# A change to a kernel

A Trainium2 kernel in Tile for eight cores. Each change is traced through the code before it is run; then its result is given, and at the end why.

## The inputs

From the reference program:

~~~python
kernel_name = 'mk_adaln_d1_jaxref_r8_065c93'
~~~

The reference program's inputs, by name, type and shape, before any split over the cores:

~~~text
L0_attn_hidden_states: bfloat16 [4, 1024, 128]
L0_attn_q_a: bfloat16 [16, 128, 64]
L0_attn_q_b: bfloat16 [16, 64, 8]
L0_attn_k_a: bfloat16 [16, 128, 64]
L0_attn_k_b: bfloat16 [16, 64, 8]
L0_attn_v_w: bfloat16 [128, 128]
L0_attn_v_b: bfloat16 [128]
L0_attn_o_w: bfloat16 [128, 128]
L0_attn_o_b: bfloat16 [128]
L0_ffn_gate_w: bfloat16 [128, 8]
L0_ffn_bias: bfloat16 [8]
L0_ffn_up_w: bfloat16 [8, 128, 512]
L0_ffn_up_b: bfloat16 [8, 512]
L0_ffn_down_w: bfloat16 [8, 512, 128]
L0_ffn_down_b: bfloat16 [8, 128]
L0_ffn_sw_up: bfloat16 [128, 512]
L0_ffn_sb_up: bfloat16 [512]
L0_ffn_sw_down: bfloat16 [512, 128]
L0_ffn_sb_down: bfloat16 [128]
L0_c: bfloat16 [4, 128]
L0_wmod: bfloat16 [128, 768]
~~~

## The kernel

This version passes the check below.

~~~python
import numpy as np
import concourse.bass as bass
import concourse.tile as tile
from concourse import mybir
BF = mybir.dt.bfloat16
F32 = mybir.dt.float32
I32 = mybir.dt.int32
AF = mybir.ActivationFunctionType
OP = mybir.AluOpType
AX = mybir.AxisListType
ET = mybir.EngineType
P = 128
H = 16
NE = 8
SCALE = float(1.0 / np.sqrt(8.0))
def input_shard_spec():
    return {
        "L0_attn_hidden_states": (("core_a", "core_b"), None, None),
        "L0_c": (("core_a", "core_b"), None),
    }
def bank_kinds(hf):
    kinds = []
    if hf == 1:
        for s in range(4):
            for jp in range(2):
                kinds.append([(s, 2 * jp, 2, 0, 256, 0, False)])
    b = 4 * hf
    for jp in range(2):
        kinds.append([(b, 2 * jp, 2, 0, 256, 0, True)])
    for jp in range(2):
        kinds.append([(b + 1, 2 * jp, 2, 64, 192, 0, True), (b + 3, 2 * jp, 2, 192, 64, 384, True)])
    kinds.append([(b + 2, 0, 4, 128, 128, 0, True)])
    return kinds
def kernel(tc, ins, outs):
    nc = tc.nc
    I = {k[3:]: v for k, v in ins.items()}
    out = outs[0]
    pid = nc.partition_id()
    par = nc.snap(pid % 2, min_val=0, max_val=1)
    mask_np = np.zeros((2, P, 64), np.float32)
    for c in range(2):
        for j in range(64):
            mask_np[c, : 4 * (j // 2) + 2 * c + j % 2 + 1, j] = 1.0
    mask_d = nc.inline_tensor(mask_np, name="maskc")
    with (
        tc.tile_pool(name="const", bufs=1) as cp,
        tc.tile_pool(name="work", bufs=2) as wp,
        tc.tile_pool(name="pt", bufs=4) as ptp,
        tc.tile_pool(name="small", bufs=4) as sp,
        tc.tile_pool(name="ps3", bufs=1, space=bass.MemoryType.PSUM) as ps3,
        tc.tile_pool(name="ps2", bufs=1, space=bass.MemoryType.PSUM) as ps2,
        tc.tile_pool(name="psY", bufs=2, space=bass.MemoryType.PSUM) as psY,
        tc.tile_pool(name="psM", bufs=1, space=bass.MemoryType.PSUM) as psM,
    ):
        def t3():
            return ps3.tile([P, 3, 512], F32, name="S3", tag="S3")
        def t2():
            return ps2.tile([P, 2, 512], F32, name="S2", tag="S2")
        def tY():
            return psY.tile([P, 512], F32, name="Y", tag="Y")
        def tM(shape=(P, 512), dt=F32):
            return psM.tile(list(shape), dt, name="M", tag="M")
        x_sb = cp.tile([P, 2, 4, P], BF, name="x_sb")
        xv = I["attn_hidden_states"][0].rearrange("(f p i) d -> f p i d", f=2, i=4)
        nc.sync.dma_start(out=x_sb[:, 0], in_=xv[0])
        c_col = cp.tile([P, 1], BF, name="c_col")
        nc.scalar.dma_start(out=c_col[:], in_=I["c"].rearrange("o k -> k o"))
        wmod = cp.tile([P, 768], BF, name="wmod")
        nc.scalar.dma_start(out=wmod[:], in_=I["wmod"][:, :])
        qa = cp.tile([P, H, 64], BF, name="qa")
        ka = cp.tile([P, H, 64], BF, name="ka")
        nc.sync.dma_start(out=ka[:], in_=I["attn_k_a"].rearrange("h d r -> d h r"))
        qb = cp.tile([P, 8, 16], BF, name="qb")
        kb = cp.tile([P, 8, 16], BF, name="kb")
        nc.vector.memset(kb[:], 0.0)
        nc.vector.memset(qb[:], 0.0)
        for (t_, nm) in ((kb, "attn_k_b"), (qb, "attn_q_b")):
            v_ = I[nm].rearrange("(p two) r e -> two r p e", two=2)
            for h2 in range(2):
                nc.gpsimd.dma_start(out=t_[64 * h2:64 * h2 + 64, :, 8 * h2:8 * h2 + 8], in_=v_[h2])
        nc.sync.dma_start(out=qa[:], in_=I["attn_q_a"].rearrange("h d r -> d h r"))
        ident = cp.tile([P, P], BF, name="ident")
        nc.gpsimd.memset(ident[:], 0.0)
        nc.gpsimd.affine_select(out=ident[:], in_=ident[:], compare_op=OP.not_equal, fill=1.0, base=0, pattern=[[-1, P]], channel_multiplier=1)
        vaug = [cp.tile([P, 4, H, 32], BF, name=f"vaug{f}") for f in range(2)]
        nc.gpsimd.memset(vaug[0][:], 1.0)
        vw = cp.tile([P, P], BF, name="vw")
        nc.sync.dma_start(out=vw[:], in_=I["attn_v_w"][:, :])
        mask = cp.tile([P, 64], BF, name="mask")
        nc.gpsimd.dma_start(out=mask[:], in_=mask_d[bass.ds(par, 1)].rearrange("o p j -> p (o j)"))
        nc.gpsimd.memset(vaug[1][:], 1.0)
        nc.sync.dma_start(out=x_sb[:, 1], in_=xv[1])
        ow = cp.tile([P, P], BF, name="ow")
        nc.sync.dma_start(out=ow[:], in_=I["attn_o_w"][:, :])
        vb_col = cp.tile([P, 1], BF, name="vb_col")
        nc.sync.dma_start(out=vb_col[:], in_=I["attn_v_b"].rearrange("(k o) -> k o", o=1))
        ob_col = cp.tile([P, 1], BF, name="ob_col")
        nc.sync.dma_start(out=ob_col[:], in_=I["attn_o_b"].rearrange("(k o) -> k o", o=1))
        gate_w = cp.tile([P, NE], BF, name="gate_w")
        nc.sync.dma_start(out=gate_w[:], in_=I["ffn_gate_w"][:, :])
        gbias_row = cp.tile([1, NE], BF, name="gbias_row")
        nc.sync.dma_start(out=gbias_row[:], in_=I["ffn_bias"].rearrange("(o e) -> o e", o=1))
        upw = cp.tile([P, NE + 1, 512], BF, name="upw")
        dnw = cp.tile([P, NE + 1, 4, P], BF, name="dnw")
        nc.sync.dma_start(out=upw[:, NE], in_=I["ffn_sw_up"][:, :])
        nc.sync.dma_start(out=dnw[:, NE], in_=I["ffn_sw_down"].rearrange("(p c) d -> p c d", c=4))
        upb = cp.tile([P, NE + 1, 4], BF, name="upb")
        nc.sync.dma_start(out=upb[:, 0:NE], in_=I["ffn_up_b"].rearrange("e (p c) -> p e c", c=4))
        nc.sync.dma_start(out=upb[:, NE], in_=I["ffn_sb_up"].rearrange("(p c) -> p c", c=4))
        dnb = cp.tile([1, NE + 1, 2, P], BF, name="dnb")
        for i in range(2):
            nc.sync.dma_start(out=dnb[:, 0:NE, i], in_=I["ffn_down_b"].rearrange("(o e) d -> o e d", o=1))
            nc.sync.dma_start(out=dnb[:, NE, i], in_=I["ffn_sb_down"].rearrange("(o d) -> o d", o=1))
        for e in range(0, NE, 2):
            nc.sync.dma_start(out=upw[:, e:e + 2], in_=I["ffn_up_w"][e:e + 2].rearrange("e d i -> d e i"))
            nc.sync.dma_start(out=dnw[:, e:e + 2], in_=I["ffn_down_w"][e:e + 2].rearrange("e (p c) d -> p e c d", c=4))
        ones = cp.tile([P, P], BF, name="ones")
        nc.vector.memset(ones[:], 1.0)
        silu = sp.tile([P, 1], F32, name="silu")
        nc.scalar.activation(silu[:], c_col[:], AF.Tanh, scale=0.5)
        nc.vector.tensor_scalar(silu[:], silu[:], 0.5, 0.5, OP.mult, OP.add)
        nc.vector.tensor_tensor(silu[:], silu[:], c_col[:], OP.mult)
        silu3 = cp.tile([P, 3], BF, name="silu3")
        for k in range(3):
            nc.vector.tensor_copy(silu3[:, k:k + 1], silu[:])
            if k < 2:
                nc.vector.tensor_tensor(silu[:], silu[:], silu3[:, k:k + 1], OP.subtract)
        mod_ps = tY()
        for k in range(6):
            nc.tensor.matmul(mod_ps[:, 3 * k:3 * k + 3], wmod[:, 128 * k:128 * k + 128], silu3[:], start=True, stop=True)
        mod = cp.tile([P, 6], F32, name="mod")
        nc.vector.tensor_reduce(mod[:], mod_ps[:, 0:18].rearrange("p (k t) -> p k t", t=3), AX.X, OP.add)
        cap1 = cp.tile([P, 2], F32, name="cap1")
        nc.vector.tensor_scalar_add(cap1[:], mod[:, 1:5:3], 1.0)
        def rsqrt(v, n):
            y = sp.tile([P, n], F32, name="rsq")
            t = sp.tile([P, n], F32, name="rsqt")
            nc.vector.tensor_scalar(y[:].bitcast(I32), v.bitcast(I32), 1, -1, OP.logical_shift_right, OP.bitwise_xor)
            nc.vector.tensor_scalar_add_int(y[:].bitcast(I32), y[:].bitcast(I32), 0x5F3759DF + 1)
            for _ in range(3):
                nc.vector.scalar_tensor_tensor(t[:], y[:], -0.5, y[:], OP.mult, OP.mult)
                nc.vector.tensor_tensor(t[:], t[:], v, OP.mult)
                nc.vector.scalar_tensor_tensor(y[:], t[:], 1.5, y[:], OP.add, OP.mult)
            return y
        def layernorm(src, n, dst):
            mv = sp.tile([P, n, 2], F32, name="mv")
            for s in range(n):
                st = sp.tile([P, 6], F32, name="st")
                nc.vector.bn_stats(st[:], src[:, s])
                nc.vector.bn_aggr(mv[:, s], st[:])
            ve = sp.tile([P, n], F32, name="ve")
            nc.vector.tensor_scalar_add(ve[:], mv[:, :, 1], 1e-5)
            r = rsqrt(ve[:], n)
            for s in range(n):
                nc.vector.tensor_scalar(dst[:, s], src[:, s], mv[:, s, 0:1], r[:, s:s + 1], OP.subtract, OP.mult)
        Wk = cp.tile([P, P], BF, name="Wk")
        Wq = cp.tile([P, 4, P], BF, name="Wq")
        nc.vector.memset(Wq[:], 0.0)
        def combine(a_, b_, pt, which):
            tp = pt.bitcast(BF) if False else pt
            for pr in range(8):
                nc.tensor.transpose(tp[:, pr], a_[:, 2 * pr:2 * pr + 2].rearrange("d h r -> d (h r)"), ident[:])
            aT = wp.tile([P, 8, P], BF, name="aT")
            nc.vector.tensor_copy(aT[:], tp[:])
            w_ps = tY()
            for pr in range(8):
                nc.tensor.matmul(w_ps[:, 16 * pr:16 * pr + 16], aT[:, pr], b_[:, pr], start=True, stop=True)
            if which == "k":
                nc.vector.tensor_copy(Wk[:], w_ps[:, 0:P])
            else:
                for j in range(4):
                    nc.vector.tensor_copy(
                        Wq[:, j].rearrange("d (i jj e) -> d i jj e", i=4, jj=4)[:, :, j],
                        w_ps[:, 0:P].rearrange("d (i jj e) -> d i jj e", i=4, jj=4)[:, :, j],
                    )
        hT = cp.tile([P, 1024], BF, name="hT")
        kT = [cp.tile([P, 512], BF, name=f"kT{f}") for f in range(2)]
        qT = [cp.tile([P, 4, 256], BF, name=f"qT{f}") for f in range(2)]
        vwT = cp.tile([P, P], BF, name="vwT")
        def prep(f):
            xh = cp.tile([P, 4, P], BF, name=f"xh{f}")
            layernorm(x_sb[:, f], 4, xh)
            yield
            tp = tM((P, 4, P), BF)
            for s in range(4):
                nc.tensor.transpose(tp[:, s], xh[:, s], ident[:])
            nc.vector.tensor_scalar(
                hT[:, 512 * f:512 * f + 512].rearrange("d (p i) -> d i p", i=4),
                tp[:], cap1[:, 0:1], mod[:, 0:1], OP.mult, OP.add)
            yield
            ps = tM()
            nc.tensor.matmul(ps[:], Wk[:], hT[:, 512 * f:512 * f + 512], start=True, stop=True)
            nc.vector.tensor_copy(kT[f][:], ps[:])
            yield
            own = hT[:, 512 * f:512 * f + 512].rearrange("d (p c i) -> d c p i", c=2, i=2)
            for jp in range(2):
                ps = tM()
                for jj in range(2):
                    nc.tensor.matmul(ps[:, 256 * jj:256 * jj + 256], Wq[:, 2 * jp + jj], own[:, bass.ds(par, 1)].rearrange("d c p i -> d (c p) i"), start=True, stop=True)
                nc.vector.tensor_copy(qT[f][:, 2 * jp:2 * jp + 2].rearrange("p j q -> p (j q)"), ps[:])
                yield
            ps = tM()
            for s in range(4):
                nc.tensor.matmul(ps[:, 128 * s:128 * s + 128], hT[:, 512 * f + 128 * s:512 * f + 128 * s + 128], vwT[:], start=True, stop=True)
            nc.vector.tensor_copy(vaug[f][:, :, :, 0:8], ps[:].rearrange("p (s h e) -> p s h e", s=4, h=H))
            yield
        p0 = prep(0)
        next(p0)
        combine(ka, kb, ps3.tile([P, 8, P], BF, name="tpk", tag="S3"), "k")
        combine(qa, qb, ps2.tile([P, 8, P], BF, name="tpq", tag="S2"), "q")
        tv = tY()
        tvb = psY.tile([P, P], BF, name="tvb", tag="Y")
        nc.tensor.transpose(tvb[:], vw[:], ident[:])
        nc.vector.tensor_copy(vwT[:], tvb[:])
        for _ in p0:
            pass
        gg = cp.tile([P, 2], F32, name="gg")
        owgT = cp.tile([P, P], BF, name="owgT")
        brow = cp.tile([1, 2, P], BF, name="brow")
        gb_bc = cp.tile([P, P], F32, name="gb_bc")
        def late_consts():
            sgn = sp.tile([P, 2], F32, name="sgn")
            m2 = mod[:, 2:6:3]
            nc.vector.scalar_tensor_tensor(gg[:], m2, -1.0, m2, OP.mult, OP.max)
            nc.vector.tensor_scalar(sgn[:], m2, 0.0, 2.0, OP.is_ge, OP.mult)
            nc.vector.tensor_scalar_add(sgn[:], sgn[:], -1.0)
            nc.vector.scalar_tensor_tensor(gg[:], gg[:], 0.25, sgn[:], OP.max, OP.mult)
            owg = cp.tile([P, P], BF, name="owg")
            nc.vector.tensor_scalar(owg[:], ow[:], gg[:, 0:1], None, OP.mult)
            obg = cp.tile([P, 1], BF, name="obg")
            nc.vector.tensor_tensor(obg[:], ob_col[:], gg[:, 0:1], OP.mult)
            dgb = cp.tile([P, P], BF, name="dgb")
            nc.vector.tensor_scalar(dgb[:], ident[:], gg[:, 1:2], None, OP.mult)
            tp = tM((P, P), BF)
            nc.tensor.transpose(tp[:], owg[:], ident[:])
            nc.vector.tensor_copy(owgT[:], tp[:])
            yield
            ps = tM()
            nc.tensor.matmul(ps[0:1, 0:P], vb_col[:], owgT[:], start=True, stop=False)
            nc.tensor.matmul(ps[0:1, 0:P], obg[:], ident[:], start=False, stop=True)
            nc.vector.tensor_copy(brow[:, 0], ps[0:1, 0:P])
            nc.vector.tensor_copy(brow[:, 1], ps[0:1, 0:P])
            yield
            ps = tM()
            nc.tensor.matmul(ps[:, 0:P], ones[:], dgb[:], start=True, stop=True)
            nc.vector.tensor_copy(gb_bc[:], ps[:, 0:P])
            yield
        Zall = cp.tile([P, 2, 2, H], F32, name="Zall")
        x1 = [cp.tile([P, 2, P], F32, name=f"x1{f}") for f in range(2)]
        h2T = [cp.tile([P, 2, P], BF, name=f"h2T{f}") for f in range(2)]
        wgt = [cp.tile([P, 2, NE], F32, name=f"wgt{f}") for f in range(2)]
        Ytiles = {}
        def chain(f):
            yT = wp.tile([P, 4, 256], BF, name="yT")
            for jp in range(2):
                nc.vector.tensor_copy(yT[:, 2 * jp:2 * jp + 2].rearrange("p j q -> p (j q)"), Ytiles[f][jp][:])
            yield
            yn = tM((P, 2, 4, P), BF)
            for i2 in range(2):
                for j in range(4):
                    nc.tensor.transpose(yn[:, i2, j], yT[:, j, i2:256:2], ident[:])
            ynr = yn[:].rearrange("p t j (i e) -> p t j i e", e=32)
            Z = Zall[:, f].rearrange("p t (i j) -> p t j i", j=4)
            rz = sp.tile([P, 2, 4, 4], F32, name="rz")
            ynat = wp.tile([P, 2, H, 8], BF, name="ynat")
            for t in range(2):
                nc.vector.tensor_copy(Z[:, t], ynr[:, t, :, :, 8])
                nc.vector.reciprocal(rz[:, t], Z[:, t])
                nc.vector.tensor_tensor(
                    ynat[:, t].rearrange("p (i j) e -> p j i e", j=4), ynr[:, t, :, :, 0:8],
                    rz[:, t].unsqueeze(3).to_broadcast([P, 4, 4, 8]), OP.mult)
            yield
            tp = tM((P, 2, P), BF)
            for t in range(2):
                nc.tensor.transpose(tp[:, t], ynat[:, t].rearrange("p h e -> p (h e)"), ident[:])
            ynT = wp.tile([P, 2, P], BF, name="ynT")
            nc.vector.tensor_copy(ynT[:], tp[:])
            yield
            o_ps = tM()
            nc.tensor.matmul(o_ps[:, 0:256], ones[0:1, :], brow[:].rearrange("o i d -> o (i d)"), start=True, stop=False, skip_group_check=True)
            for t in range(2):
                nc.tensor.matmul(o_ps[:, 128 * t:128 * t + 128], ynT[:, t], owgT[:], start=False, stop=(t == 1), skip_group_check=True)
            nc.vector.tensor_tensor(
                x1[f][:], o_ps[:, 0:256].rearrange("p (i d) -> p i d", i=2),
                x_sb[:, f].rearrange("p (c i) d -> p c i d", c=2)[:, bass.ds(par, 1)].rearrange("p c i d -> p (c i) d"), OP.add)
            xh2 = wp.tile([P, 2, P], BF, name="xh2")
            layernorm(x1[f], 2, xh2)
            yield
            tp = tM((P, 2, P), BF)
            for t in range(2):
                nc.tensor.transpose(tp[:, t], xh2[:, t], ident[:])
            nc.vector.tensor_scalar(h2T[f][:], tp[:], cap1[:, 1:2], mod[:, 3:4], OP.mult, OP.add)
            yield
            g_ps = tM()
            for t in range(2):
                nc.tensor.matmul(g_ps[:, 8 * t:8 * t + 8], h2T[f][:, t], gate_w[:], start=True, stop=False)
                nc.tensor.matmul(g_ps[:, 8 * t:8 * t + 8], ones[0:1, :], gbias_row[:], start=False, stop=True)
            sc = sp.tile([P, 2, NE], F32, name="sc")
            nc.scalar.activation(sc[:], g_ps[:, 0:16].rearrange("p (i e) -> p i e", i=2), AF.Tanh, scale=0.5)
            nc.vector.tensor_scalar(sc[:], sc[:], 0.5, 0.5, OP.mult, OP.add)
            m8 = sp.tile([P, 2, 8], F32, name="m8")
            for t in range(2):
                nc.vector.max(m8[:, t], sc[:, t])
            den = sp.tile([P, 2], F32, name="den")
            nc.vector.scalar_tensor_tensor(den[:], m8[:, :, 0], 1e-6, m8[:, :, 1], OP.add, OP.add)
            nc.vector.reciprocal(den[:], den[:])
            for t in range(2):
                nc.vector.scalar_tensor_tensor(wgt[f][:, t], sc[:, t], m8[:, t, 1:2], sc[:, t], OP.is_ge, OP.mult)
            nc.vector.tensor_tensor(wgt[f][:], wgt[f][:], den[:].unsqueeze(2).to_broadcast([P, 2, NE]), OP.mult)
            yield
        banks = [(f, kind, i) for f in range(2) for kind in bank_kinds(f) for i in range(4)]
        groups = []
        pos = 0
        while pos < len(banks):
            n = 3 if len(groups) % 2 == 0 else 2
            groups.append(banks[pos:pos + n])
            pos += n
        pts = {}
        def qk(g):
            grp = groups[g]
            S = t3() if g % 2 == 0 else t2()
            for pc in range(2):
                for b, (f, kind, i) in enumerate(grp):
                    if pc < len(kind):
                        s, j0, nj, q0, n, off, _ = kind[pc]
                        nc.tensor.matmul(
                            S[:, b, off:off + nj * n],
                            kT[s // 4][32 * i:32 * i + 32, 128 * (s % 4):128 * (s % 4) + 128],
                            qT[f][32 * i:32 * i + 32, j0:j0 + nj, q0:q0 + n],
                            start=True, stop=True)
            nb = len(grp)
            PT = ptp.tile([P, 3, 512], BF, name="PT")
            nc.scalar.activation(PT[:, 0:nb], S[:, 0:nb], AF.Exp, scale=SCALE)
            b = 0
            while b < nb:
                geo = [p[2:] for p in grp[b][1]]
                e = b + 1
                while e < nb and [p[2:] for p in grp[e][1]] == geo:
                    e += 1
                for (s, j0, nj, q0, n, off, diag) in grp[b][1]:
                    if diag:
                        v = PT[:, b:e, off:off + nj * n].rearrange("p b (j n) -> p b j n", n=n)[:, :, :, 0:64]
                        nc.vector.tensor_tensor(v, v, mask[:].unsqueeze(1).unsqueeze(1).to_broadcast([P, e - b, nj, 64]), OP.mult)
                b = e
            pts[g] = PT
        def pv(g):
            grp = groups[g]
            PT = pts.pop(g)
            for pc in range(2):
                for jj in range(4):
                    for b, (f, kind, i) in enumerate(grp):
                        if pc < len(kind) and jj < kind[pc][2]:
                            s, j0, nj, q0, n, off, _ = kind[pc]
                            j = j0 + jj
                            if f not in Ytiles:
                                Ytiles[f] = [tY(), tY()]
                            nc.tensor.matmul(
                                Ytiles[f][j // 2][32 * i:32 * i + 32, 256 * (j % 2) + q0:256 * (j % 2) + q0 + n],
                                vaug[s // 4][:, s % 4, 4 * i + j],
                                PT[:, b, off + jj * n:off + jj * n + n],
                                start=(s == 0 and j % 2 == 0), stop=False,
                                skip_group_check=True)
        def step(gens):
            while gens:
                try:
                    next(gens[0])
                    return
                except StopIteration:
                    gens.pop(0)
        n_a = 4 * len(bank_kinds(0))
        lastA = max(g for g, grp in enumerate(groups) if any(b[0] == 0 for b in grp))
        firstB = min(g for g, grp in enumerate(groups) if any(b[0] == 1 for b in grp))
        fill = [prep(1), late_consts()]
        acc = [cp.tile([P, 2, P], F32, name=f"acc{f}") for f in range(2)]
        mine = [cp.tile([P, 2, P], BF, name=f"mine{f}") for f in range(2)]
        every = [cp.tile([P, 8, 256], BF, name=f"every{f}") for f in range(2)]
        def expert(f, e, k):
            h2f = h2T[f][:].rearrange("d i t -> d (i t)")
            U = (t3() if k % 2 == 0 else t2())
            hact = wp.tile([P, 4, 256], BF, name="hact")
            for c in range(4):
                u = U[:, c // 2, 256 * (c % 2):256 * (c % 2) + 256]
                nc.tensor.matmul(u, upw[:, e, c:512:4], h2f, start=True, stop=True)
                nc.scalar.activation(hact[:, c], u, AF.Gelu, bias=upb[:, e, c:c + 1])
            return hact
        def expert_down(f, e, hact):
            d_ps = tY()
            nc.tensor.matmul(d_ps[:, 0:256], ones[0:1, :], dnb[:, e].rearrange("o i d -> o (i d)"), start=True, stop=False, skip_group_check=True)
            for c in range(4):
                for t in range(2):
                    nc.tensor.matmul(d_ps[:, 128 * t:128 * t + 128], hact[:, c, 128 * t:128 * t + 128], dnw[:, e, c], start=False, stop=(c == 3 and t == 1), skip_group_check=True)
            if e == NE:
                nc.vector.tensor_copy(acc[f][:], d_ps[:, 0:256].rearrange("p (i d) -> p i d", i=2))
            else:
                for t in range(2):
                    nc.vector.scalar_tensor_tensor(acc[f][:, t], d_ps[:, 128 * t:128 * t + 128], wgt[f][:, t, e:e + 1], acc[f][:, t], OP.mult, OP.add)
        def finish_half(f):
            mx = sp.tile([P, 2], F32, name="mx")
            nc.vector.tensor_reduce(mx[:], acc[f][:], AX.X, OP.max, apply_absolute_value=True)
            nc.vector.tensor_scalar_add(mx[:], mx[:], 1e-5)
            nc.vector.reciprocal(mx[:], mx[:])
            for t in range(2):
                nc.vector.scalar_tensor_tensor(acc[f][:, t], acc[f][:, t], mx[:, t:t + 1], gb_bc[:], OP.mult, OP.mult)
            nc.vector.tensor_tensor(mine[f][:], acc[f][:], x1[f][:], OP.add)
            with tc.collective(replica_groups=[list(range(8))], shared_outs=[every[f][:]], sems=1) as cc:
                (recv,) = cc.sems
                cc.remote_dma_broadcast_einops(every[f][:], mine[f][:].rearrange("p i d -> p (i d)"), remote_sem=recv, repeat="R p f -> S p R f")
                cc.wait_inc(recv, 16, acquire=[every[f][:]])
            nc.sync.dma_start(
                out=out.rearrange("b (f p c i) d -> f p b (c i d)", f=2, c=2, i=2)[f],
                in_=every[f][:].rearrange("p (b c) x -> p b (c x)", c=2))
        with tc.manual_schedule(engines={ET.PE}):
            qk(0)
            qk(1)
            for g in range(len(groups)):
                if g + 2 == firstB:
                    while fill:
                        step(fill)
                if g + 2 < len(groups):
                    qk(g + 2)
                pv(g)
                if g == lastA:
                    fill.append(chain(0))
                    step(fill)
                elif g > 0:
                    step(fill)
            while fill:
                step(fill)
            fill = [chain(1)]
            step(fill)
            order = [NE] + list(range(NE))
            pend = None
            for f in range(2):
                for k, e in enumerate(order):
                    ha = expert(f, e, k)
                    if pend is not None:
                        expert_down(*pend)
                        if pend[0] == 0 and f == 1:
                            finish_half(0)
                    pend = (f, e, ha)
                    step(fill)
                while fill:
                    step(fill)
            expert_down(*pend)
        finish_half(1)
~~~

## The check

Each version is built for the chip and then run in the instruction-level simulator with its race detector on. The run must end, and the outputs must be finite and agree with the reference within bounds. A version can fail by a data race, a semaphore race, a deadlock, NaN or inf, wrong values, a read of memory that it has not written, or a refusal by the build. The simulator fills memory that was never written with NaN and refuses most reads of bytes that still belong to an earlier tile. Tile gives a tile its slot at its first write; tiles of one tag take their slots in the order in which the code first writes them, while other ready work may be reordered; a deadlock over slots is found when the kernel is built.

## Change 1, to the kernel above

~~~diff
--- before.py
+++ after.py
@@ -47,48 +47,44 @@
         tc.tile_pool(name="work", bufs=2) as wp,
         tc.tile_pool(name="pt", bufs=4) as ptp,
         tc.tile_pool(name="small", bufs=4) as sp,
-        tc.tile_pool(name="ps3", bufs=1, space=bass.MemoryType.PSUM) as ps3,
-        tc.tile_pool(name="ps2", bufs=1, space=bass.MemoryType.PSUM) as ps2,
-        tc.tile_pool(name="psY", bufs=2, space=bass.MemoryType.PSUM) as psY,
-        tc.tile_pool(name="psM", bufs=1, space=bass.MemoryType.PSUM) as psM,
+        tc.tile_pool(name="ps", bufs=1, space=bass.MemoryType.PSUM) as ps,
     ):
+        def bank(b, shape=(P, 512), dt=F32, nb=1):
+            return ps.tile(list(shape), dt, name=f"b{b}", offset=2048 * b, bufs=1, tag=f"b{b}_{nb}")
         def t3():
-            return ps3.tile([P, 3, 512], F32, name="S3", tag="S3")
+            return bank(0, (P, 3, 512), nb=3)
         def t2():
-            return ps2.tile([P, 2, 512], F32, name="S2", tag="S2")
-        def tY():
-            return psY.tile([P, 512], F32, name="Y", tag="Y")
+            return bank(3, (P, 2, 512), nb=2)
         def tM(shape=(P, 512), dt=F32):
-            return psM.tile(list(shape), dt, name="M", tag="M")
+            return bank(7, shape, dt)
+        ms = tc.manual_schedule(engines={ET.PE, ET.DVE, ET.Activation})
+        ms.__enter__()
+        ident = cp.tile([P, P], BF, name="ident")
+        nc.gpsimd.memset(ident[:], 0.0)
+        nc.gpsimd.affine_select(out=ident[:], in_=ident[:], compare_op=OP.not_equal, fill=1.0, base=0, pattern=[[-1, P]], channel_multiplier=1)
         x_sb = cp.tile([P, 2, 4, P], BF, name="x_sb")
         xv = I["attn_hidden_states"][0].rearrange("(f p i) d -> f p i d", f=2, i=4)
         nc.sync.dma_start(out=x_sb[:, 0], in_=xv[0])
         c_col = cp.tile([P, 1], BF, name="c_col")
         nc.scalar.dma_start(out=c_col[:], in_=I["c"].rearrange("o k -> k o"))
+        ka = cp.tile([P, 8, P], BF, name="ka")
+        nc.sync.dma_start(out=ka[:], in_=I["attn_k_a"].rearrange("h (a i t) r -> (h a) i (t r)", i=8, t=2))
         wmod = cp.tile([P, 768], BF, name="wmod")
         nc.scalar.dma_start(out=wmod[:], in_=I["wmod"][:, :])
-        qa = cp.tile([P, H, 64], BF, name="qa")
-        ka = cp.tile([P, H, 64], BF, name="ka")
-        nc.sync.dma_start(out=ka[:], in_=I["attn_k_a"].rearrange("h d r -> d h r"))
-        qb = cp.tile([P, 8, 16], BF, name="qb")
-        kb = cp.tile([P, 8, 16], BF, name="kb")
-        nc.vector.memset(kb[:], 0.0)
-        nc.vector.memset(qb[:], 0.0)
+        qa = cp.tile([P, 8, P], BF, name="qa")
+        nc.sync.dma_start(out=qa[:], in_=I["attn_q_a"].rearrange("h (a i t) r -> (h a) i (t r)", i=8, t=2))
+        qb = cp.tile([P, H, 8], BF, name="qb")
+        kb = cp.tile([P, H, 8], BF, name="kb")
         for (t_, nm) in ((kb, "attn_k_b"), (qb, "attn_q_b")):
-            v_ = I[nm].rearrange("(p two) r e -> two r p e", two=2)
             for h2 in range(2):
-                nc.gpsimd.dma_start(out=t_[64 * h2:64 * h2 + 64, :, 8 * h2:8 * h2 + 8], in_=v_[h2])
-        nc.sync.dma_start(out=qa[:], in_=I["attn_q_a"].rearrange("h d r -> d h r"))
-        ident = cp.tile([P, P], BF, name="ident")
-        nc.gpsimd.memset(ident[:], 0.0)
-        nc.gpsimd.affine_select(out=ident[:], in_=ident[:], compare_op=OP.not_equal, fill=1.0, base=0, pattern=[[-1, P]], channel_multiplier=1)
+                nc.gpsimd.dma_start(out=t_[64 * h2:64 * h2 + 64], in_=I[nm].rearrange("h r e -> r h e"))
         vaug = [cp.tile([P, 4, H, 32], BF, name=f"vaug{f}") for f in range(2)]
         nc.gpsimd.memset(vaug[0][:], 1.0)
-        vw = cp.tile([P, P], BF, name="vw")
-        nc.sync.dma_start(out=vw[:], in_=I["attn_v_w"][:, :])
         mask = cp.tile([P, 64], BF, name="mask")
         nc.gpsimd.dma_start(out=mask[:], in_=mask_d[bass.ds(par, 1)].rearrange("o p j -> p (o j)"))
         nc.gpsimd.memset(vaug[1][:], 1.0)
+        vw = cp.tile([P, P], BF, name="vw")
+        nc.sync.dma_start(out=vw[:], in_=I["attn_v_w"][:, :])
         nc.sync.dma_start(out=x_sb[:, 1], in_=xv[1])
         ow = cp.tile([P, P], BF, name="ow")
         nc.sync.dma_start(out=ow[:], in_=I["attn_o_w"][:, :])
@@ -116,6 +112,35 @@
             nc.sync.dma_start(out=dnw[:, e:e + 2], in_=I["ffn_down_w"][e:e + 2].rearrange("e (p c) d -> p e c d", c=4))
         ones = cp.tile([P, P], BF, name="ones")
         nc.vector.memset(ones[:], 1.0)
+        Wk = cp.tile([P, P], BF, name="Wk")
+        Wq = cp.tile([P, 4, P], BF, name="Wq")
+        nc.vector.memset(Wq[:], 0.0)
+        def rsqrt(v, n):
+            y = sp.tile([P, n], F32, name="rsq")
+            t = sp.tile([P, n], F32, name="rsqt")
+            nc.vector.tensor_scalar(y[:].bitcast(I32), v.bitcast(I32), 1, -1, OP.logical_shift_right, OP.bitwise_xor)
+            nc.vector.tensor_scalar_add_int(y[:].bitcast(I32), y[:].bitcast(I32), 0x5F3759DF + 1)
+            for _ in range(2):
+                nc.vector.scalar_tensor_tensor(t[:], y[:], -0.5, y[:], OP.mult, OP.mult)
+                nc.vector.tensor_tensor(t[:], t[:], v, OP.mult)
+                nc.vector.scalar_tensor_tensor(y[:], t[:], 1.5, y[:], OP.add, OP.mult)
+            return y
+        def layernorm(src, n, dst):
+            mv = sp.tile([P, n, 2], F32, name="mv")
+            sts = []
+            for s in range(n):
+                st = sp.tile([P, 6], F32, name="st")
+                nc.vector.bn_stats(st[:], src[:, s])
+                sts.append(st)
+            for s in range(n):
+                nc.vector.bn_aggr(mv[:, s], sts[s][:])
+            ve = sp.tile([P, n], F32, name="ve")
+            nc.vector.tensor_scalar_add(ve[:], mv[:, :, 1], 1e-5)
+            r = rsqrt(ve[:], n)
+            for s in range(n):
+                nc.vector.tensor_scalar(dst[:, s], src[:, s], mv[:, s, 0:1], r[:, s:s + 1], OP.subtract, OP.mult)
+        def perm(ap):
+            return ap.rearrange("p (a t) -> p t a", t=2)
         silu = sp.tile([P, 1], F32, name="silu")
         nc.scalar.activation(silu[:], c_col[:], AF.Tanh, scale=0.5)
         nc.vector.tensor_scalar(silu[:], silu[:], 0.5, 0.5, OP.mult, OP.add)
@@ -125,95 +150,94 @@
             nc.vector.tensor_copy(silu3[:, k:k + 1], silu[:])
             if k < 2:
                 nc.vector.tensor_tensor(silu[:], silu[:], silu3[:, k:k + 1], OP.subtract)
-        mod_ps = tY()
+        mod_ps = bank(5)
         for k in range(6):
-            nc.tensor.matmul(mod_ps[:, 3 * k:3 * k + 3], wmod[:, 128 * k:128 * k + 128], silu3[:], start=True, stop=True)
+            w = wmod[:, 128 * k:128 * k + 128]
+            nc.tensor.matmul(mod_ps[:, 3 * k:3 * k + 3], perm(w) if k < 2 else w, silu3[:], start=True, stop=True)
         mod = cp.tile([P, 6], F32, name="mod")
-        nc.vector.tensor_reduce(mod[:], mod_ps[:, 0:18].rearrange("p (k t) -> p k t", t=3), AX.X, OP.add)
         cap1 = cp.tile([P, 2], F32, name="cap1")
-        nc.vector.tensor_scalar_add(cap1[:], mod[:, 1:5:3], 1.0)
-        def rsqrt(v, n):
-            y = sp.tile([P, n], F32, name="rsq")
-            t = sp.tile([P, n], F32, name="rsqt")
-            nc.vector.tensor_scalar(y[:].bitcast(I32), v.bitcast(I32), 1, -1, OP.logical_shift_right, OP.bitwise_xor)
-            nc.vector.tensor_scalar_add_int(y[:].bitcast(I32), y[:].bitcast(I32), 0x5F3759DF + 1)
-            for _ in range(3):
-                nc.vector.scalar_tensor_tensor(t[:], y[:], -0.5, y[:], OP.mult, OP.mult)
-                nc.vector.tensor_tensor(t[:], t[:], v, OP.mult)
-                nc.vector.scalar_tensor_tensor(y[:], t[:], 1.5, y[:], OP.add, OP.mult)
-            return y
-        def layernorm(src, n, dst):
-            mv = sp.tile([P, n, 2], F32, name="mv")
-            for s in range(n):
-                st = sp.tile([P, 6], F32, name="st")
-                nc.vector.bn_stats(st[:], src[:, s])
-                nc.vector.bn_aggr(mv[:, s], st[:])
-            ve = sp.tile([P, n], F32, name="ve")
-            nc.vector.tensor_scalar_add(ve[:], mv[:, :, 1], 1e-5)
-            r = rsqrt(ve[:], n)
-            for s in range(n):
-                nc.vector.tensor_scalar(dst[:, s], src[:, s], mv[:, s, 0:1], r[:, s:s + 1], OP.subtract, OP.mult)
-        Wk = cp.tile([P, P], BF, name="Wk")
-        Wq = cp.tile([P, 4, P], BF, name="Wq")
-        nc.vector.memset(Wq[:], 0.0)
-        def combine(a_, b_, pt, which):
-            tp = pt.bitcast(BF) if False else pt
-            for pr in range(8):
-                nc.tensor.transpose(tp[:, pr], a_[:, 2 * pr:2 * pr + 2].rearrange("d h r -> d (h r)"), ident[:])
-            aT = wp.tile([P, 8, P], BF, name="aT")
-            nc.vector.tensor_copy(aT[:], tp[:])
-            w_ps = tY()
-            for pr in range(8):
-                nc.tensor.matmul(w_ps[:, 16 * pr:16 * pr + 16], aT[:, pr], b_[:, pr], start=True, stop=True)
-            if which == "k":
-                nc.vector.tensor_copy(Wk[:], w_ps[:, 0:P])
-            else:
-                for j in range(4):
-                    nc.vector.tensor_copy(
-                        Wq[:, j].rearrange("d (i jj e) -> d i jj e", i=4, jj=4)[:, :, j],
-                        w_ps[:, 0:P].rearrange("d (i jj e) -> d i jj e", i=4, jj=4)[:, :, j],
-                    )
         hT = cp.tile([P, 1024], BF, name="hT")
         kT = [cp.tile([P, 512], BF, name=f"kT{f}") for f in range(2)]
         qT = [cp.tile([P, 4, 256], BF, name=f"qT{f}") for f in range(2)]
         vwT = cp.tile([P, P], BF, name="vwT")
-        def prep(f):
-            xh = cp.tile([P, 4, P], BF, name=f"xh{f}")
-            layernorm(x_sb[:, f], 4, xh)
-            yield
-            tp = tM((P, 4, P), BF)
+        xh = [cp.tile([P, 4, P], BF, name=f"xh{f}") for f in range(2)]
+        def to_hT(f, tp, eng):
             for s in range(4):
-                nc.tensor.transpose(tp[:, s], xh[:, s], ident[:])
-            nc.vector.tensor_scalar(
-                hT[:, 512 * f:512 * f + 512].rearrange("d (p i) -> d i p", i=4),
-                tp[:], cap1[:, 0:1], mod[:, 0:1], OP.mult, OP.add)
-            yield
-            ps = tM()
-            nc.tensor.matmul(ps[:], Wk[:], hT[:, 512 * f:512 * f + 512], start=True, stop=True)
-            nc.vector.tensor_copy(kT[f][:], ps[:])
-            yield
+                nc.tensor.transpose(tp[:, s], perm(xh[f][:, s]), ident[:])
+            dst = hT[:, 512 * f:512 * f + 512].rearrange("d (p i) -> d i p", i=4)
+            if eng == "act":
+                nc.scalar.activation(dst, tp[:], AF.Identity, bias=mod[:, 0:1], scale=cap1[:, 0:1])
+            else:
+                nc.vector.tensor_scalar(dst, tp[:], cap1[:, 0:1], mod[:, 0:1], OP.mult, OP.add)
+        def copy(eng, dst, src):
+            if eng == "act":
+                nc.scalar.copy(dst, src)
+            else:
+                nc.vector.tensor_copy(dst, src)
+        def to_kT(f, pt, eng):
+            nc.tensor.matmul(pt[:], Wk[:], hT[:, 512 * f:512 * f + 512], start=True, stop=True)
+            copy(eng, kT[f][:], pt[:])
+        def to_qT(f, jp, pt, eng):
             own = hT[:, 512 * f:512 * f + 512].rearrange("d (p c i) -> d c p i", c=2, i=2)
-            for jp in range(2):
-                ps = tM()
-                for jj in range(2):
-                    nc.tensor.matmul(ps[:, 256 * jj:256 * jj + 256], Wq[:, 2 * jp + jj], own[:, bass.ds(par, 1)].rearrange("d c p i -> d (c p) i"), start=True, stop=True)
-                nc.vector.tensor_copy(qT[f][:, 2 * jp:2 * jp + 2].rearrange("p j q -> p (j q)"), ps[:])
-                yield
-            ps = tM()
+            for jj in range(2):
+                nc.tensor.matmul(pt[:, 256 * jj:256 * jj + 256], Wq[:, 2 * jp + jj], own[:, bass.ds(par, 1)].rearrange("d c p i -> d (c p) i"), start=True, stop=True)
+            copy(eng, qT[f][:, 2 * jp:2 * jp + 2].rearrange("p j q -> p (j q)"), pt[:])
+        def to_v(f, pt, eng):
             for s in range(4):
-                nc.tensor.matmul(ps[:, 128 * s:128 * s + 128], hT[:, 512 * f + 128 * s:512 * f + 128 * s + 128], vwT[:], start=True, stop=True)
-            nc.vector.tensor_copy(vaug[f][:, :, :, 0:8], ps[:].rearrange("p (s h e) -> p s h e", s=4, h=H))
-            yield
-        p0 = prep(0)
-        next(p0)
-        combine(ka, kb, ps3.tile([P, 8, P], BF, name="tpk", tag="S3"), "k")
-        combine(qa, qb, ps2.tile([P, 8, P], BF, name="tpq", tag="S2"), "q")
-        tv = tY()
-        tvb = psY.tile([P, P], BF, name="tvb", tag="Y")
-        nc.tensor.transpose(tvb[:], vw[:], ident[:])
+                nc.tensor.matmul(pt[:, 128 * s:128 * s + 128], hT[:, 512 * f + 128 * s:512 * f + 128 * s + 128], vwT[:], start=True, stop=True)
+            copy(eng, vaug[f][:, :, :, 0:8], pt[:].rearrange("p (s h e) -> p s h e", s=4, h=H))
+        def low_rank_T(a_, pt, eng):
+            for i in range(8):
+                nc.tensor.transpose(pt[:, i], a_[:, i], ident[:])
+            aT = wp.tile([P, 8, P], BF, name="aT")
+            copy(eng, aT[:], pt[:])
+            return aT
+        def combine(aT, b_, pt):
+            for h in range(H):
+                for t in range(2):
+                    nc.tensor.matmul(
+                        pt[64 * t:64 * t + 64, 8 * h:8 * h + 8],
+                        aT[64 * t:64 * t + 64, :, 8 * h:8 * h + 8].rearrange("r i a -> r a i"),
+                        b_[64 * t:64 * t + 64, h], start=True, stop=True)
+        layernorm(x_sb[:, 0], 4, xh[0])
+        nc.vector.tensor_reduce(mod[:], mod_ps[:, 0:18].rearrange("p (k t) -> p k t", t=3), AX.X, OP.add)
+        nc.vector.tensor_scalar_add(cap1[:], mod[:, 1:5:3], 1.0)
+        aTk = low_rank_T(ka, bank(0, (P, 8, P), BF), "act")
+        wk_ps = bank(2)
+        combine(aTk, kb, wk_ps)
+        nc.vector.tensor_copy(Wk[:], wk_ps[:, 0:P])
+        aTq = low_rank_T(qa, bank(1, (P, 8, P), BF), "act")
+        to_hT(0, bank(6, (P, 4, P), BF), "dve")
+        wq_ps = bank(3)
+        combine(aTq, qb, wq_ps)
+        for j in range(4):
+            nc.vector.tensor_copy(
+                Wq[:, j].rearrange("d (i jj e) -> d i jj e", i=4, jj=4)[:, :, j],
+                wq_ps[:, 0:P].rearrange("d (i jj e) -> d i jj e", i=4, jj=4)[:, :, j],
+            )
+        to_kT(0, bank(7), "act")
+        to_qT(0, 0, bank(5), "dve")
+        to_qT(0, 1, bank(6), "act")
+        tvb = bank(4, (P, P), BF)
+        nc.tensor.transpose(tvb[:], perm(vw[:]), ident[:])
         nc.vector.tensor_copy(vwT[:], tvb[:])
-        for _ in p0:
-            pass
+        def prep1():
+            to_v(0, bank(7), "dve")
+            yield
+            layernorm(x_sb[:, 1], 4, xh[1])
+            yield
+            yield
+            to_hT(1, tM((P, 4, P), BF), "dve")
+            yield
+            to_qT(1, 0, tM(), "dve")
+            yield
+            to_qT(1, 1, tM(), "dve")
+            yield
+        def prep1b():
+            to_kT(1, tM(), "dve")
+            yield
+            to_v(1, tM(), "dve")
+            yield
         gg = cp.tile([P, 2], F32, name="gg")
         owgT = cp.tile([P, P], BF, name="owgT")
         brow = cp.tile([1, 2, P], BF, name="brow")
@@ -331,6 +355,10 @@
             nb = len(grp)
             PT = ptp.tile([P, 3, 512], BF, name="PT")
             nc.scalar.activation(PT[:, 0:nb], S[:, 0:nb], AF.Exp, scale=SCALE)
+            pts[g] = PT
+        def masks(g):
+            grp = groups[g]
+            PT, nb = pts[g], len(groups[g])
             b = 0
             while b < nb:
                 geo = [p[2:] for p in grp[b][1]]
@@ -342,7 +370,6 @@
                         v = PT[:, b:e, off:off + nj * n].rearrange("p b (j n) -> p b j n", n=n)[:, :, :, 0:64]
                         nc.vector.tensor_tensor(v, v, mask[:].unsqueeze(1).unsqueeze(1).to_broadcast([P, e - b, nj, 64]), OP.mult)
                 b = e
-            pts[g] = PT
         def pv(g):
             grp = groups[g]
             PT = pts.pop(g)
@@ -353,7 +380,7 @@
                             s, j0, nj, q0, n, off, _ = kind[pc]
                             j = j0 + jj
                             if f not in Ytiles:
-                                Ytiles[f] = [tY(), tY()]
+                                Ytiles[f] = [bank(5), bank(6)]
                             nc.tensor.matmul(
                                 Ytiles[f][j // 2][32 * i:32 * i + 32, 256 * (j % 2) + q0:256 * (j % 2) + q0 + n],
                                 vaug[s // 4][:, s % 4, 4 * i + j],
@@ -370,21 +397,25 @@
         n_a = 4 * len(bank_kinds(0))
         lastA = max(g for g, grp in enumerate(groups) if any(b[0] == 0 for b in grp))
         firstB = min(g for g, grp in enumerate(groups) if any(b[0] == 1 for b in grp))
-        fill = [prep(1), late_consts()]
+        fill = [prep1(), prep1b(), late_consts()]
         acc = [cp.tile([P, 2, P], F32, name=f"acc{f}") for f in range(2)]
         mine = [cp.tile([P, 2, P], BF, name=f"mine{f}") for f in range(2)]
         every = [cp.tile([P, 8, 256], BF, name=f"every{f}") for f in range(2)]
+        ndown = [0]
         def expert(f, e, k):
             h2f = h2T[f][:].rearrange("d i t -> d (i t)")
-            U = (t3() if k % 2 == 0 else t2())
             hact = wp.tile([P, 4, 256], BF, name="hact")
-            for c in range(4):
-                u = U[:, c // 2, 256 * (c % 2):256 * (c % 2) + 256]
-                nc.tensor.matmul(u, upw[:, e, c:512:4], h2f, start=True, stop=True)
-                nc.scalar.activation(hact[:, c], u, AF.Gelu, bias=upb[:, e, c:c + 1])
+            for c2 in range(2):
+                U = bank((2 * k + c2) % 5, (P, 2, 256))
+                for c1 in range(2):
+                    nc.tensor.matmul(U[:, c1], upw[:, e, 2 * c2 + c1:512:4], h2f, start=True, stop=True)
+                for c1 in range(2):
+                    c = 2 * c2 + c1
+                    nc.scalar.activation(hact[:, c], U[:, c1], AF.Gelu, bias=upb[:, e, c:c + 1])
             return hact
         def expert_down(f, e, hact):
-            d_ps = tY()
+            d_ps = bank(5 + ndown[0] % 2)
+            ndown[0] += 1
             nc.tensor.matmul(d_ps[:, 0:256], ones[0:1, :], dnb[:, e].rearrange("o i d -> o (i d)"), start=True, stop=False, skip_group_check=True)
             for c in range(4):
                 for t in range(2):
@@ -409,37 +440,40 @@
             nc.sync.dma_start(
                 out=out.rearrange("b (f p c i) d -> f p b (c i d)", f=2, c=2, i=2)[f],
                 in_=every[f][:].rearrange("p (b c) x -> p b (c x)", c=2))
-        with tc.manual_schedule(engines={ET.PE}):
-            qk(0)
-            qk(1)
-            for g in range(len(groups)):
-                if g + 2 == firstB:
-                    while fill:
-                        step(fill)
-                if g + 2 < len(groups):
-                    qk(g + 2)
-                pv(g)
-                if g == lastA:
-                    fill.append(chain(0))
+        for g in range(2):
+            qk(g)
+        masks(0)
+        for g in range(len(groups)):
+            if g + 2 == firstB:
+                while len(fill) > 2:
                     step(fill)
-                elif g > 0:
-                    step(fill)
+            if g + 2 < len(groups):
+                qk(g + 2)
+            if g + 1 < len(groups):
+                masks(g + 1)
+            pv(g)
+            if g == lastA:
+                fill.append(chain(0))
+            step(fill)
+        while fill:
+            step(fill)
+        fill = [chain(1)]
+        step(fill)
+        order = [NE] + list(range(NE))
+        pend = None
+        k = 0
+        for f in range(2):
+            for e in order:
+                ha = expert(f, e, k)
+                k += 1
+                if pend is not None:
+                    expert_down(*pend)
+                    if pend[:2] == (0, NE - 1):
+                        finish_half(0)
+                pend = (f, e, ha)
+                step(fill)
             while fill:
                 step(fill)
-            fill = [chain(1)]
-            step(fill)
-            order = [NE] + list(range(NE))
-            pend = None
-            for f in range(2):
-                for k, e in enumerate(order):
-                    ha = expert(f, e, k)
-                    if pend is not None:
-                        expert_down(*pend)
-                        if pend[0] == 0 and f == 1:
-                            finish_half(0)
-                    pend = (f, e, ha)
-                    step(fill)
-                while fill:
-                    step(fill)
-            expert_down(*pend)
+        expert_down(*pend)
         finish_half(1)
+        ms.__exit__(None, None, None)
~~~

### Trace

1. The hunks, in order.
 a. Pools `ps3`, `ps2`, `psY` (bufs=2), `psM` become one pool `ps`. `bank(b, ...)` gives tag `b{b}_{nb}`, `bufs=1`, byte offset 2048*b. `t3` is banks 0-2, `t2` banks 3-4, `tM` bank 7; `tY` is gone.
 b. `manual_schedule` now covers PE, DVE and Activation over the whole body.
 c. `ka`, `qa` become [P, 8, P]; `kb`, `qb` become [P, H, 8], both halves filled; their memsets go.
 d. `layernorm` is split, Newton steps go 3 to 2; `perm` reorders the feature axis.
 e. `combine` writes 64-partition halves of one bank; the prep is split into `to_*` helpers.
 f. `prep(1)` becomes `prep1()` and `prep1b()`; the old `prep(0)` tail (V of half 0) moves into `prep1`.
 g. `qk` loses its masking to `masks(g)`.
 h. `Ytiles[f] = [bank(5), bank(6)]`, one slot each.
 i. Experts use `bank((2 * k + c2) % 5)`, down projections banks 5 and 6.
 j. The main loop: `while len(fill) > 2`, `step(fill)` at every g.

2. Low-rank layout. d = 16a + 2i + t. `"h (a i t) r -> (h a) i (t r)"` gives 16*8 = 128 partitions, 8, and 2*64 = 128 columns. After the transpose aT is [(t r), i, (h a)]. `combine` takes 64 rows, columns (a, i) = 64, and lands at partition 64t + 8a + i, which is 64t + d//2. `perm` puts d at 64t + d//2 too, in `mod` (k < 2), `xh` and `vw`. The orders agree. `kb` is [128, 16, 8], both halves written by DMA, so its lost memset leaves no unwritten byte.

3. Are the two halves in one bank a conflict? t=0 uses row tile 0 and partitions 0-63; t=1 uses row tile 64 and partitions 64-127. The Trainium skill (PSUM page) gives the vendor rule that different row tiles may not access one bank at once, while its measured collision is for the same bank and quadrant; here quadrants differ. This is possible trouble, not certain. `start=True` clears bits only on the quadrants written, and nothing accumulates here.

4. Bank sizes: (P, 8, P) BF is 2048 bytes, (P, 2, 256) F32 is 2048 bytes, (P, 2, 4, P) BF is 2048 bytes; each fits one bank. Offsets reach 7*2048 + 2048 = 16384, the PSUM size. How tags that overlap by offset (`b0_3` and `b0_1`) are accounted is builder code not printed. The early tiles in those banks have their last reads written before `qk(0)`.

5. Who writes `vaug[0]` columns 0:8 before `pv(0)` reads them? Before the loop: `qk(0)`, `qk(1)`, `masks(0)`. Trip g=0: `qk(2)`, `masks(1)`, `pv(0)`, then `step(fill)`, whose first call runs `to_v(0, bank(7), "dve")`. The earlier writer is only `nc.gpsimd.memset(vaug[0][:], 1.0)`. So `pv(0)` multiplies by ones in the V columns, and `to_v(0)` becomes a later write held behind that read. Group 0 then contributes finite wrong numbers. That is a value fault, certain if the kernel runs.

6. Group boundaries. `bank_kinds(0)` has 2 + 2 + 1 = 5 kinds, 20 banks; groups of 3, 2, 3, 2, ... take 20 in exactly 8 groups, 0 to 7. So `lastA` = 7, `firstB` = 8, no mixed group. `bank_kinds(1)` has 8 + 5 = 13 kinds, 52 banks: groups 8 to 27 take 50, group 28 takes 2.

7. The fill list, starting as [prep1, prep1b, late_consts].
 g=0: `to_v(0)`. g=1: layernorm. g=2: the empty yield. g=3: `to_hT(1)`. g=4: `to_qT(1, 0)`. g=5: `to_qT(1, 1)`.
 g=6: `g + 2 == firstB` and len is 3, so one step pops `prep1` and runs `to_kT(1)`; len is 2 and the loop ends. `qk(8)` follows, with `qT[1]` written. The step at the end of g=6 runs `to_v(1)`.
 g=7: `pv(7)`, then `fill.append(chain(0))`. The list is [prep1b (spent), late_consts, chain(0)]. `step` serves `gens[0]`: it pops `prep1b` and runs the first part of `late_consts`, not `chain(0)`.
 g=8: second part of `late_consts`. g=9: third part. g=10: `late_consts` ends, and `chain(0)` makes its first step.

8. Does that delay matter for the Y banks? `pv(8)` at g=8 finds f=1 absent and does `Ytiles[f] = [bank(5), bank(6)]`. These have tags `b5_1` and `b6_1` with one slot each, still held by `Ytiles[0]`. The readers of `Ytiles[0]` are the copies into `yT` at the top of `chain(0)`, written at g=10. In the former code all fill was drained at g=6, so `chain(0)` made its first step at g=7, ahead of `pv(8)`; here it does not.

9. Can the DVE copies run early enough to free the slots? DVE is in `manual_schedule`, so its order is the written one. Before the `yT` copy stand the g=8 `late_consts` copies into `brow`, which read a PE matmul written after `pv(8)`. Also `masks(11)`, at g=10, needs `Exp` of group 11, whose `qk(11)` is issued on PE at g=9, also after `pv(8)`. PE is in written order too. The cycle: `pv(8)`'s first write waits for the release of `Ytiles[0]`; the release waits for the `yT` copies; those stand behind the `brow` copies on DVE; the `brow` copies wait for a matmul that stands behind `pv(8)` on PE. No order of other engines opens it.

10. Might the second Y tile use another slot? `bufs=1` and a fixed offset leave none. The Y tile's release needs all its accessors, and the `yT` copies are accessors.

11. Remaining places. `finish_half(0)` is moved to `pend[:2] == (0, NE - 1)`, reached when expert f=1, first e, is emitted; the same place as formerly. Expert banks 0-4 rotate with running k: k=0 uses 0, 1; k=2 uses 4, 0; k=17 uses 34%5=4 and 0; each U is read in its own trip. Down banks 5 and 6 alternate after `chain(1)` has made its first step, so they follow the same order safely. Two Newton steps for the rsqrt are a small accuracy loss.

12. Weighing. The slot cycle over banks 5 and 6 is certain and found when the kernel is built, before any value is computed. The ones in `vaug[0]` at `pv(0)` would show only in a run. A build refusal of the multi-dimension stationary operands or of overlapping offsets is possible, yet no printed line shows it. The forecast is a deadlock over the Y slots.

Verdict before the run: it deadlocks (chance of passing: 3 in 100).

### Result

The version was refused by the build.

~~~text
AssertionError: matmul: the stationary operand (lhsT) lowers to [[768, 128], [1, 2], [2, 64]], which must be a [K, M] pattern with exactly one free dimension (got 3 dims including the partition dim); slice or rearrange lhsT so its free dims merge (the compiler back end: "RHS AP can only have one free dimension")
~~~

## Trying a fix

A stationary operand needs one free dimension. [[768, 128], [1, 2], [2, 64]] is `perm(w)`: row step 768 is `wmod`'s, t steps by 1 over 2, a by 2 over 64. The first `k < 2` matmul meets it. The same slip stands in the `perm` transposes of `xh` and `vw` (in.T @ identity) and in `combine`, whose a and i step by 1 and 128. Two 64-column matmuls supply `mod`; permuted writes of `xh` and a permuted copy of `vw` keep their transposes whole; storing `aT` as (h a), i makes 64 columns contiguous. This keeps the feature order in `mod`, `vw`, `Wk` and `Wq`. The patch also mends steps 5 and 8 to 9, hidden behind this refusal: V of half 0 before `pv(0)`, and the `yT` copies before `pv(8)`.

~~~diff
--- before.py
+++ after.py
@@ -139,5 +139,8 @@
             r = rsqrt(ve[:], n)
             for s in range(n):
-                nc.vector.tensor_scalar(dst[:, s], src[:, s], mv[:, s, 0:1], r[:, s:s + 1], OP.subtract, OP.mult)
+                o_, i_ = dst[:, s], src[:, s]
+                if n == 4:
+                    o_, i_ = o_.rearrange("p (t a) -> p t a", t=2), perm(i_)
+                nc.vector.tensor_scalar(o_, i_, mv[:, s, 0:1], r[:, s:s + 1], OP.subtract, OP.mult)
         def perm(ap):
             return ap.rearrange("p (a t) -> p t a", t=2)
@@ -154,5 +157,9 @@
         for k in range(6):
             w = wmod[:, 128 * k:128 * k + 128]
-            nc.tensor.matmul(mod_ps[:, 3 * k:3 * k + 3], perm(w) if k < 2 else w, silu3[:], start=True, stop=True)
+            if k < 2:
+                for t in range(2):
+                    nc.tensor.matmul(mod_ps[64 * t:64 * t + 64, 3 * k:3 * k + 3], wmod[:, 128 * k + t:128 * k + 128:2], silu3[:], start=True, stop=True)
+            else:
+                nc.tensor.matmul(mod_ps[:, 3 * k:3 * k + 3], w, silu3[:], start=True, stop=True)
         mod = cp.tile([P, 6], F32, name="mod")
         cap1 = cp.tile([P, 2], F32, name="cap1")
@@ -164,5 +171,5 @@
         def to_hT(f, tp, eng):
             for s in range(4):
-                nc.tensor.transpose(tp[:, s], perm(xh[f][:, s]), ident[:])
+                nc.tensor.transpose(tp[:, s], xh[f][:, s], ident[:])
             dst = hT[:, 512 * f:512 * f + 512].rearrange("d (p i) -> d i p", i=4)
             if eng == "act":
@@ -190,6 +197,6 @@
             for i in range(8):
                 nc.tensor.transpose(pt[:, i], a_[:, i], ident[:])
-            aT = wp.tile([P, 8, P], BF, name="aT")
-            copy(eng, aT[:], pt[:])
+            aT = wp.tile([P, P, 8], BF, name="aT")
+            copy(eng, aT[:].rearrange("p c i -> p i c"), pt[:])
             return aT
         def combine(aT, b_, pt):
@@ -198,5 +205,5 @@
                     nc.tensor.matmul(
                         pt[64 * t:64 * t + 64, 8 * h:8 * h + 8],
-                        aT[64 * t:64 * t + 64, :, 8 * h:8 * h + 8].rearrange("r i a -> r a i"),
+                        aT[64 * t:64 * t + 64, 8 * h:8 * h + 8].rearrange("r a i -> r (a i)"),
                         b_[64 * t:64 * t + 64, h], start=True, stop=True)
         layernorm(x_sb[:, 0], 4, xh[0])
@@ -220,5 +227,7 @@
         to_qT(0, 1, bank(6), "act")
         tvb = bank(4, (P, P), BF)
-        nc.tensor.transpose(tvb[:], perm(vw[:]), ident[:])
+        vwp = cp.tile([P, P], BF, name="vwp")
+        nc.vector.tensor_copy(vwp[:].rearrange("p (t a) -> p t a", t=2), perm(vw[:]))
+        nc.tensor.transpose(tvb[:], vwp[:], ident[:])
         nc.vector.tensor_copy(vwT[:], tvb[:])
         def prep1():
@@ -444,4 +453,5 @@
             qk(g)
         masks(0)
+        step(fill)
         for g in range(len(groups)):
             if g + 2 == firstB:
@@ -455,4 +465,5 @@
             if g == lastA:
                 fill.append(chain(0))
+                next(fill[-1])
             step(fill)
         while fill:
~~~

Every stationary operand then has one free dimension, and `mod`, `vw`, `Wk` and `Wq` share one order. The early `step(fill)` writes V before `pv(0)`; at g=6 two generators remain and `qT[1]` is ready. `next(fill[-1])` frees banks 5 and 6 before `pv(8)`, while `late_consts` still precedes the rest of `chain(0)`. `vwp` adds 256 bytes per partition. Remaining risks: the two row tiles in one bank, tags that overlap by offset, and the collectives under the wider manual schedule. Chance of passing: 72 in 100.

The patched version passed the check.

The pass confirms that the patch cures the refusal, and that the row tiles, the tags that overlap by offset and the collectives under the wider schedule get through the check; the patched version was not run on a chip. No run tested `step(fill)` or `next(fill[-1])` alone. The feature order of change 1 is kept in `mod`, `vw`, `Wk` and `Wq` at the price of `vwp`, one Vector copy and two more matmuls; `layernorm` is keyed on `n == 4`. A direct `to_v(0, ...)` call before the loop would serve for V.

## Why change 1 failed

The rule is the builder's, as its message words it: a stationary operand is a [K, M] pattern with one free dimension. A reordered view meets it only where its dims merge. Before the change each such view did: `rearrange("d h r -> d (h r)")` merges adjacent dims, and `upw[:, e, c:512:4]` has one step.

Two rules stand behind the other hunks. A value must be written before the read that needs it. A tile in a one-slot tag waits for the last use of the former tile, so that use must not itself wait, through its data or through the fixed order of its engine, for the new tile's first write.

On a chip. The build refuses this version, so no program exists and nothing reaches a chip.

The trace in hindsight. Step 2 stopped short, though what it states is true. It checked the index order, closed with "The orders agree", and never formed the steps of those views as stationary operands. Step 12 then set "the multi-dimension stationary operands" aside because no printed line showed a refusal. The two forms of operand in the former kernel, one merged and one with a single step, hinted at the limit.

Step 12 also ranked the faults badly: an operand refused while the matmul is being written precedes any search for a slot cycle. Its forecast of a deadlock was therefore false as the outcome of the build.

Steps 5, 7, 8 and 10 recount correctly from the code, and so does the cycle through the `brow` copies in step 9. The other wait that step 9 names is false: group 11 holds two banks of a kind with s = 1, whose last field `diag` is False, so `masks(11)` emits no instruction and holds nothing on DVE. The cycle does not need it. No run showed either fault: the build stopped before them, and the patched version mends both together with the operands.

To carry over. When a change reorders a matmul's or transpose's stationary operand through a rearranged view, write out its [step, count] pairs and check that the free dims merge into one, besides checking that the index order is right.
